# A change to a kernel

A Trainium2 kernel in raw Bass. Each change is traced through the code before it is run; then its result is given, and at the end why.

## The inputs

The reference program's inputs, by name, type and shape:

~~~text
L0_attn_x: float32 [2, 1024, 128]
L0_attn_Wg_w: float32 [128, 128]
L0_attn_Wg_b: float32 [128]
L0_attn_Wr_w: float32 [128, 128]
L0_attn_Wr_b: float32 [128]
L0_attn_Wk_w: float32 [128, 128]
L0_attn_Wk_b: float32 [128]
L0_attn_Wv_w: float32 [128, 128]
L0_attn_Wv_b: float32 [128]
L0_attn_Wo_w: float32 [128, 128]
L0_attn_Wo_b: float32 [128]
L0_attn_mg: float32 [128]
L0_attn_mr: float32 [128]
L0_attn_mk: float32 [128]
L0_attn_mv: float32 [128]
L0_attn_w: float32 [16, 8]
L0_attn_u: float32 [16, 8]
L0_ffn_Wqkv: float32 [6, 128, 3072]
L0_ffn_q_scale: float32 [6, 64]
L0_ffn_k_scale: float32 [6, 64]
L0_ffn_Wo: float32 [6, 1024, 128]
L0_ffn_ln_g: float32 [6, 128]
L0_ffn_ln_b: float32 [6, 128]
L0_ffn_W1: float32 [6, 128, 682]
L0_ffn_b1: float32 [6, 682]
L0_ffn_W2: float32 [6, 341, 128]
L0_ffn_b2: float32 [6, 128]
L0_c: float32 [2, 128]
L0_wmod: float32 [128, 768]
L1_attn_w_qkv: float32 [3072, 128]
L1_attn_w_out: float32 [128, 1024]
L1_attn_rel_bias: float32 [255, 16]
L1_ffn_gate_w: float32 [128, 8]
L1_ffn_w1: float32 [8, 128, 512]
L1_ffn_b1: float32 [8, 512]
L1_ffn_w2: float32 [8, 512, 128]
L1_ffn_b2: float32 [8, 128]
L1_c: float32 [2, 128]
L1_wmod: float32 [128, 768]
~~~

## The kernel

This version passes the check below. Parts that the changes do not touch are left out, as marked.

~~~python
from contextlib import ExitStack
import concourse.bass as bass
import concourse.mybir as mybir
F32 = mybir.dt.float32
BF16 = mybir.dt.bfloat16
F32R = mybir.dt.float32r
U32 = mybir.dt.uint32
ALU = mybir.AluOpType
ACT = mybir.ActivationFunctionType
AX = mybir.AxisListType
P = 128
B = 2
N = 1024
TOK = B * N
CH = 512
# ... lines 16 to 40 left out
        bank = whole.enter_context(nc.psum_tensor("bank", [P, 8, CH], F32))
# ... lines 42 to 56 left out
def time_mixing_and_local(nc, A, sb, sem, bank, ident, mean_w, eps, x_main, h_in, h_mid, mod, gate_a):
# ... lines 58 to 63 left out
    with ExitStack() as ctx:
# ... lines 65 to 98 left out
        att, att_t = prob, prob_t
# ... lines 100 to 115 left out
        S = type("S", (), sems)
# ... lines 117 to 133 left out
        def last_rows(t, u):
            return rows(last_flat(t, u), len(batches(u)))
# ... lines 136 to 152 left out
        def rows(t, n):
            return t.rearrange("p (a k) -> p a k", a=n)
        wmod = rows(v_tok[:, :, :, :].rearrange("p a b n -> p (a b n)")[:, 0:2 * 6 * P], 2)
        tm_w = rows(w_1[:, 1, 0:5 * P], 5)
        group_mean_w, g_center, g_mix = (w_2[:, 1, i, :] for i in range(3))
        stat = rows(prob[:, :, :, :, :].rearrange("p a h b k -> p (a h b k)"), NCH)
        mixed = v[:, :, :, :, :].rearrange("p r w h d -> p (r w h d)").rearrange("p (r i n) -> p r i n", r=2, i=4)
        diff, key = (rows(q_t[:, i, :, :].rearrange("p h t -> p (h t)"), 2) for i in range(2))
        acc = rows(prob_t[:, :, :, :].rearrange("p r h t -> p (r h t)"), NCH)
        kv = rows(w_o[:, 1, :, :].rearrange("p h t -> p (h t)"), 2)
        gates = mixed[:, :, 3, :]
        g_stat = stat
        last_stat = rows(w_o[:, 0, :, :].rearrange("p h t -> p (h t)"), 2)
# ... lines 166 to 194 left out
        def wait_place(eng, k):
            if k >= WS:
                layer, j = (k - WS) // WCH, (k - WS) % WCH
                g = SLOTS * layer + SLOTS - 1
                if j < 4:
                    eng.wait_ge(S.proj, 4 * g + j + 1)
                else:
                    eng.wait_ge(S.v_proj, 2 * g + j - 4 + 1)
        uses = {}
        for i in STEPS:
# ... lines 205 to 211 left out
            if live(i - 2):
                uses["att", i - 2, 0] = len(uses)
                uses["att", i - 2, 1] = len(uses)
# ... lines 215 to 221 left out
            if even(i, 6) is not None:
# ... lines 223 to 225 left out
            if even(i, 5) is not None:
# ... lines 227 to 233 left out
        def wait_free(eng, *use):
# ... lines 235 to 238 left out
            if kind == "turn":
                eng.wait_ge(S.turn_out, 4 * of + j + 1)
            elif kind == "qk":
                eng.wait_ge(S.proj_out, 4 * of + j + 1)
            elif kind == "att":
                eng.wait_ge(S.att_out, 2 * of + j + 1)
            elif kind == "v":
                eng.wait_ge(S.v_out, 2 * of + j + 1)
            elif kind == "prob":
                eng.wait_ge(S.prob_out, 2 * of + j + 1)
            elif kind == "out":
                eng.wait_ge(S.out_done, of + 1)
            elif kind == "up":
                eng.wait_ge(S.hidden, FB * of + j + 1)
            else:
                eng.wait_ge(S.ff_out, of + 1)
# ... lines 255 to 260 left out
        def wait_layer(eng, layer):
            eng.wait_ge(s_layer[layer % 2], 64 * (layer // 2 + 1))
        with nc.Block(no_gpsimd_drain=True) as blk:
            @blk.sync
            def _(sp):
# ... lines 266 to 354 left out
                for i in STEPS:
# ... lines 356 to 359 left out
                    if even(i, -5) is not None and even(i, -5) >= 2:
# ... lines 361 to 367 left out
                    if even(i, 3) is not None:
# ... lines 369 to 392 left out
            def _(pool):
# ... lines 394 to 417 left out
                def rotate(g, a):
# ... lines 419 to 432 left out
                    pool.tensor_tensor(qr[:, g % 2, half], qr[:, g % 2, half], t_sin[:, :], ALU.add).then_inc(S.rotated, 1)
# ... lines 434 to 436 left out
                def add_bias(n):
# ... lines 438 to 440 left out
                    pool.tensor_scalar(piece(x_main, n), piece(x_main, n), bias_gated[:, n % 2:n % 2 + 1], None, ALU.add)\
# ... lines 442 to 456 left out
                pool.tensor_tensor(half_b[:, :, :], ident[:, 0:64].unsqueeze(1).to_broadcast([P, 2, 64]),
                                   ident[:, 64:P].unsqueeze(1).to_broadcast([P, 2, 64]), ALU.add).then_inc(S.cast, 1)
# ... lines 459 to 485 left out
                for i in STEPS:
# ... lines 487 to 492 left out
                    if c is not None and c >= 2:
# ... lines 494 to 503 left out
                    if c is not None and c >= 2:
                        scale_tables(c)
            @blk.tensor
            def _(pe):
# ... lines 508 to 530 left out
                def scores(g):
# ... lines 532 to 540 left out
                    for par in range(2):
                        f = slice(64 * par, 64 * par + 64)
                        if has_look(g):
                            pe.matmul(bank[:, score_bank(g, par), :], half_b[f, :, :].rearrange("p a k -> p (a k)"), mask[f, :],
                                      start=True, stop=False, skip_group_check=True)
                        else:
                            pe.matmul(bank[:, score_bank(g, par), :].rearrange("p (a k) -> p a k", a=PAIRS), ident_b[:, :],
                                      mask_first[:, :].unsqueeze(1).to_broadcast([P, PAIRS, HD]), start=True, stop=False,
                                      skip_group_check=True)
                    for hp in range(PAIRS):
                        for w in range(WPB):
                            for par in range(2):
                                f = slice(64 * par, 64 * par + 64)
                                mm = pe.matmul(bank[WIN * w:WIN * w + WIN, score_bank(g, par), hp * HD:(hp + 1) * HD],
                                               q_t[f, g % 2, hp, WIN * w:WIN * w + WIN],
                                               k_t[f, g % 2, hp, WIN * w:WIN * w + 2 * WIN],
                                               start=False, stop=True, skip_group_check=True)
# ... lines 558 to 583 left out
                def turn_att(g, n):
                    if n == 0:
                        pe.wait_ge(S.av_out, 2 * (g + 1))
                    wait_free(pe, "att", g, n)
                    for i in range(4):
                        mm = pe.transpose(bank[:, turn_bank("att", g, n), i * P:(i + 1) * P],
                                          att[:, g % 2, 4 * n + i, :, :].rearrange("p a d -> p (a d)"), ident[:, :])
# ... lines 591 to 772 left out
                for i in STEPS:
# ... lines 774 to 791 left out
                    if even(i, 5) is not None:
# ... lines 793 to 808 left out
                    if even(i, 6) is not None:
# ... lines 810 to 822 left out
                    if even(i, 5) is not None:
# ... lines 824 to 827 left out
                    if even(i, 4) is not None and i != ALL + 2:
# ... lines 829 to 837 left out
            def _(act):
                def split_high(k):
                    act.wait_ge(s_w[k % 2], 16 * (k // 2 + 1))
                    wait_place(act, k)
                    act.copy(w_high[:, k % WS, :], w_raw[:, k % 2, :]).then_inc(S.w_high, 1)
                def empty_qk(g, j):
# ... lines 844 to 847 left out
                    act.copy(qk[:, g % 2, j * CH:(j + 1) * CH], bank[:, turn_bank("qk", g, j), :]).then_inc(S.proj_out, 1)
# ... lines 849 to 854 left out
                def stage_high(c):
                    act.wait_ge(s_x[c % 2], 32 * (c // 2 + 1))
                    act.wait_ge(S.v_proj, 4 * (c - 1))
                    act.copy(x_high[:, c % 2, :, :], x_s[:, c % 2, :, :]).then_inc(S.staged_high, 1)
# ... lines 859 to 869 left out
                def empty_v(g, par):
# ... lines 871 to 873 left out
                    act.copy(v_tok[:, g % 2, par, :], bank[:, turn_bank("v", g, par), :]).then_inc(S.v_out, 1)
                def empty_turned(g, j):
# ... lines 876 to 887 left out
                    act.copy(dst, src).then_inc(S.turn_out, 1)
                def empty_prob(g, n):
# ... lines 890 to 892 left out
                    act.copy(prob_t[:, g % 2, 4 * n:4 * n + 4, :].rearrange("p h t -> p (h t)"),
                             bank[:, turn_bank("prob", g, n), :]).then_inc(S.prob_out, 1)
                def empty_att(g, n):
                    act.wait_ge(S.att_turned, 2 * g + n + 1)
                    act.copy(att_t[:, g % 2, 4 * n:4 * n + 4, :].rearrange("p h t -> p (h t)"),
                             bank[:, turn_bank("att", g, n), :]).then_inc(S.att_out, 1)
# ... lines 899 to 1037 left out
                for i in STEPS:
# ... lines 1039 to 1048 left out
                    if live(i - 2):
                        empty_att(i - 2, 0)
                        empty_att(i - 2, 1)
                    if even(i, 5) is not None:
# ... lines 1053 to 1056 left out
                    if live(i - 1) and even(i - 1, 5) is not None:
# ... lines 1058 to 1060 left out
                    if even(i, 5) is not None:
# ... lines 1062 to 1081 left out
                    if even(i, -4) is not None and even(i, -4) >= 2:
                        stage_high(even(i, -4))
                    if live(i) and even(i, 5) is None:
# ... lines 1085 to 1091 left out
                    if even(i, 5) is not None:
# ... lines 1093 to 1115 left out
                    if even(i, 4) is not None:
# ... lines 1117 to 1121 left out
            def _(dve):
                def sum_squares(g):
# ... lines 1124 to 1126 left out
                    dve.tensor_reduce(ssq[:, g % 2, :], qr[:, g % 2, :].rearrange("p (h d) -> p h d", d=HD), AX.X, ALU.add)\
# ... lines 1128 to 1156 left out
                def sum_probs(g):
# ... lines 1158 to 1161 left out
                    dve.tensor_reduce(r, prob[:, g % 2, :, :, :].rearrange("p h a k -> p (h a) k"), AX.X, ALU.add)\
# ... lines 1163 to 1165 left out
                def norm_att(g, par):
# ... lines 1167 to 1170 left out
                    dve.tensor_tensor(att[:, g % 2, :, par, :],
                                      bank[:, value_bank(g, par), :].rearrange("p (h d) -> p h d", d=HD),
                                      r.to_broadcast([P, PAIRS, HD]), ALU.mult).then_inc(S.av_out, 1)
                def add_residual(g):
                    dve.wait_ge(S.out, g + 1)
                    dve.tensor_tensor(tokens(h_mid, g), tokens(h_in, g), bank[:, turn_bank("out", g, 0), 0:BLK],
                                      ALU.add).then_inc(S.out_done, 1)
# ... lines 1178 to 1186 left out
                def hidden(c, j):
                    n, m = FB * c + j, FROWS[j]
                    dve.wait_ge(S.gated, n + 1)
                    dve.scalar_tensor_tensor(out=f_hid[0:m, j, :], in0=bank[0:m, turn_bank("up", c, j), PAIR:2 * PAIR],
                                             scalar=lvec[0:m, c // BLOCKS % 2, 3 + j:4 + j], in1=f_gate[0:m, j, :],
                                             op0=ALU.add, op1=ALU.mult).then_inc(S.hidden, 1)
                def finish(c):
# ... lines 1194 to 1196 left out
                    dve.scalar_tensor_tensor(out=block(h_in, c),
                                             in0=bank[:, turn_bank("down", c, 0), 0:PAIR].rearrange("p (b t) -> p b t", b=B),
                                             scalar=lvec[:, c // BLOCKS % 2, 2:3], in1=block(h_mid, c),
                                             op0=ALU.add, op1=ALU.add).then_inc(S.ff_out, 1)
# ... lines 1201 to 1203 left out
                def modulation(la):
                    scales, g, a = mod[:, la, 1::3, :], mod[:, la, 2::3, :], gate_a[:, la, :, :]
                    dve.wait_ge(T.mod_out, la + 1)
                    dve.tensor_scalar(scales, scales, 1.0, None, ALU.add).then_inc(T.mod, 1)
                    dve.tensor_scalar(a, g, 0.0, 2.0, ALU.is_ge, ALU.mult).then_inc(T.gate_steps, 1)
                    dve.wait_ge(T.gate_steps, 3 * la + 1)
                    dve.tensor_scalar(a, a, -1.0, None, ALU.add).then_inc(T.gate_steps, 1)
# ... lines 1211 to 1214 left out
                def first_scale(n):
# ... lines 1216 to 1221 left out
                    dve.tensor_scalar(piece(h_mid, n, PAD), stat[:, n, :], mod[:, 0, 0, n % 2:n % 2 + 1], None, ALU.add)\
# ... lines 1223 to 1234 left out
                def mix(n, i, used):
# ... lines 1236 to 1238 left out
                    dve.scalar_tensor_tensor(out=mixed[:, n % 2, i, :], in0=diff[:, n % 2, :], scalar=vec[:, share:share + 1],
                                             in1=piece(h_mid, n, PAD, 1), op0=ALU.mult, op1=ALU.add).then_inc(T.mix, 1)
                def keys_values(n):
# ... lines 1242 to 1245 left out
                    dve.scalar_tensor_tensor(out=kv[:, n % 2, :], in0=bank[:, VALUE[n], :], scalar=vec[:, 3:4], in1=key[:, n % 2, :],
                                             op0=ALU.add, op1=ALU.mult).then_inc(T.kv, 1)
                def scan(n):
# ... lines 1249 to 1253 left out
                    dve.tensor_tensor_scan(acc[:, n, :], decay[:, 1:2].to_broadcast([P, CH]), kv[:, n % 2, :],
                                           0.0 if n < 2 else acc[:, n - 2, CH - 1:CH], ALU.mult, ALU.add).then_inc(T.scan, 1)
                def receive(n):
                    dve.wait_ge(T.scan, n + 1)
                    dve.scalar_tensor_tensor(out=kv[:, n % 2, :], in0=kv[:, n % 2, :], scalar=vec[:, 10:11], in1=acc[:, n, :],
                                             op0=ALU.mult, op1=ALU.add).then_inc(T.wkv, 1)
                    dve.wait_ge(T.wkv, n + 1)
                    dve.wait_ge(T.proj_r, n + 1)
                    dve.scalar_tensor_tensor(out=kv[:, n % 2, :], in0=bank[:, RECEIVE[n], :], scalar=vec[:, 1:2], in1=kv[:, n % 2, :],
                                             op0=ALU.add, op1=ALU.mult).then_inc(T.rw, 1)
                def add_logs(n):
                    dve.wait_ge(T.g_ln, n + 1)
                    dve.wait_ge(T.log, n + 1)
                    dve.scalar_tensor_tensor(out=g_stat[:, n, :], in0=g_stat[:, n, :], scalar=0.5, in1=gates[:, n % 2, :],
                                             op0=ALU.mult, op1=ALU.add).then_inc(T.sum, 1)
# ... lines 1269 to 1271 left out
                def add_output(n):
# ... lines 1273 to 1276 left out
                    dve.scalar_tensor_tensor(out=piece(x_main, n), in0=bank[:, OUTPUT[n], :], scalar=mod[:, 0, 2, n % 2:n % 2 + 1],
                                             in1=piece(x_main, n), op0=ALU.mult, op1=ALU.add).then_inc(T.x, 1)
# ... lines 1279 to 1282 left out
                def last_sum(u):
                    dve.wait_ge(S.ff_out, CHUNKS - (4, 4, 2, 1, 0)[u])
                    for n, b in enumerate(batches(u)):
                        x = last_part(x_main, u)[:, n, :]
                        dve.scalar_tensor_tensor(out=x, in0=last_part(h_in, u, PAD)[:, n, :], scalar=mod[:, 0, 5, b:b + 1], in1=x,
                                                 op0=ALU.mult, op1=ALU.add).then_inc(S.last_x, 1)
# ... lines 1289 to 1350 left out
                for i in STEPS:
# ... lines 1352 to 1361 left out
                    if live(i - 1) and even(i - 1, 5) is None:
                        sum_probs(i - 1)
                    if even(i, 5) is not None:
# ... lines 1365 to 1367 left out
                    if live(i - 1) and even(i - 1, 5) is not None:
# ... lines 1369 to 1379 left out
                    if even(i, 6) is not None:
# ... lines 1381 to 1389 left out
                        shift_scores(i, 1)
                    if live(i + 2):
                        sum_squares(i + 2)
                    if i == -1:
                        add_output(3)
                    if even(i, 5) is not None:
                        for j in range(FB):
                            hidden(even(i, 5), j)
                    if live(i - 1):
                        norm_att(i - 1, 0)
                    if i == ALL + 3:
                        last_scale(2)
                    if live(i - 2) and i - 2 < ALL - 1:
                        add_residual(i - 2)
                    if live(i - 1):
                        norm_att(i - 1, 1)
                dve.wait_ge(S.ff_out, CHUNKS)
        nc.all_engine_barrier(sems_to_clear=range(min(numbers), max(numbers) + 1))
def full_attention(nc, A, sb, sem, bank, ident, h_in, h_mid, padded, x_chunk, mod):
    QB = N // P
    PER = B * QB
    UNITS = PAIRS * PER
    HALVES = PAIRS * B
    UPP = 4
    OUTS = N // 256
    KB = N // 32
    KBS = KB // QB
    JW = 256
    JPH = 12
    SCALE = HD ** -0.5
    with ExitStack() as ctx:
        def buf(name, shape, dt=F32):
            return sb(f"fa_{name}", shape, dt, ctx=ctx)
        anti_in = buf("anti_in", [P, P])
        anti = buf("anti", [P, P], F32R)
        w_out = buf("w_out", [P, 2, P])
        w = buf("w", [P, 2, 3, P])
        rel = buf("rel", [P, 2, 2 * P])
        rel_high = buf("rel_high", [P, 2, 2 * P], F32R)
        rel_low = buf("rel_low", [P, 2, 2 * P], F32R)
        qk_high = buf("qk_high", [P, 2, B, N], F32R)
        qk_low = buf("qk_low", [P, 2, B, N], F32R)
        raw = buf("raw", [P, 4, JW])
        v_tok = buf("v_tok", [P, QB, P])
        v = buf("v", [P, 2, KB, P])
        neg_max = buf("neg_max", [P, 2, 2])
        row_sum = buf("row_sum", [P, 2, QB, 3])
        inv_sum = buf("inv_sum", [P, 32])
        inv_t = buf("inv_t", [P, 32])
        inv_kept = nc.dram_tensor("inv_kept", (2 * QB, P), F32, kind="Internal").ap()
        inv_all = buf("inv_all", [P, N])
        prob = buf("prob", [P, 2, 2, N])
        prob_t = buf("prob_t", [P, 2, QB, QB, P])
        att_t = buf("att_t", [P, 2, N])
        y = buf("y", [P, 2, JW])
        names = ("load w_even w_odd w_scaled wo_even wo_odd rel_in rel rel_high rel_low anti proj raw high low v_tok v scores negmax probs turned cleared sums inv inv_t "
                 "inv_kept inv_in av att att_sum att_t out y x").split()
        sems = {n: sem(f"s_fa_{n}", ctx) for n in names}
        S = type("S", (), sems)
        numbers = [s.num for s in sems.values()]
        s_w = (S.w_even, S.w_odd)
        s_wo = (S.wo_even, S.wo_odd)
        JOBS = ((1, 0), (1, 1), (1, 2), (1, 3), (0, 0), (0, 1), (2, 0), (2, 1), (2, 2), (2, 3), (0, 2), (0, 3))
        LOWS = [j for j in range(JPH) if JOBS[j][0] < 2]
        VALUES = [j for j in range(JPH) if JOBS[j][0] == 2]
        def lows_done(half, n):
            return len(LOWS) * half + n
        def jobs_at(u):
            half, first = u // QB + 1, (0, 1, 1, 3)[u % UPP]
            if half >= HALVES:
                return []
            first += JPH * half + 6 * (u % QB // UPP)
            return [first + n for n in range((1, 0, 2, 3)[u % UPP])]
        def outs_at(u):
            half = u // QB - (3 if u % QB == 1 else 2)
            first = OUTS * half + (2 if u % QB == 1 else 0)
            return [first, first + 1] if u % UPP == 1 and 0 <= half < HALVES else []
        def weighed_at(u):
            half = u // QB - 1
            return half if 0 <= half < HALVES else None
        def att_done(u):
            return 2 * (u // QB - 1) + u % QB // UPP + 1
# ... lines 1472 to 1478 stand in the diff
            half, i = j // JPH, j % JPH
            if i in LOWS:
                eng.wait_ge(S.raw, lows_done(half, LOWS.index(i) + 1))
            else:
                eng.wait_ge(S.v_tok, len(VALUES) * half + VALUES.index(i) + 1)
        def wait_emptied(eng, u):
            if u < 0:
                wait_job_emptied(eng, JPH - 1)
                return
            for j in jobs_at(u)[-1:]:
# ... lines 1489 to 1502 stand in the diff
            @block.sync
            def _(sp):
                def load_w(p):
                    if p >= 2:
                        sp.wait_ge(S.proj, JPH * 2 * (p - 1))
                    sp.dma_start(w[:, p % 2, :, :], A["fa_w"][p]).then_inc(s_w[p % 2], 16)
                def load_w_out(p):
                    if p >= 2:
                        sp.wait_ge(S.out, OUTS * B * (p - 1))
                    sp.dma_start(w_out[:, p % 2, :], A["fa_wout"][p]).then_inc(s_wo[p % 2], 16)
                def load_rel(p):
                    if p >= 1:
                        sp.wait_ge(S.rel_low, p)
                    sp.dma_start(rel[:, :, :], A["fa_rel"][p]).then_inc(S.rel_in, 16)
                def place_v(half):
                    sp.wait_ge(S.v_tok, len(VALUES) * (half + 1))
                    if half >= 2:
                        sp.wait_ge(S.av, QB * (half - 1))
                    blocks = v[:, half % 2, :, :].rearrange("p (t i) d -> p t i d", i=4)
                    for i in range(4):
                        for a in range(4):
                            exponents = 3 * (QB * half - 1) + 4 * i + a
# ... lines 1525 to 1528 left out
                def widen_inverse(half):
# ... lines 1530 to 1532 left out
                    for a in range(4):
                        sp.dma_start(inv_kept[:, 32 * a:32 * a + 32], inv_t[32 * a:32 * a + 2 * QB, :]).then_inc(S.inv_kept, 16)
# ... lines 1535 to 1537 left out
                    for par in range(2):
                        kept = inv_kept[QB * par:QB * par + QB, :].rearrange("(o u) q -> o (u q)", o=1)
# ... lines 1540 to 1547 left out
                for half in range(1, HALVES):
# ... lines 1549 to 1555 left out
                        load_w_out(half // 2)
                widen_inverse(HALVES - 1)
                sp.wait_ge(S.load, 16)
                sp.wait_ge(S.inv_kept, 64 * HALVES)
                sp.wait_ge(S.inv_in, 32 * HALVES)
                for r in range(2):
                    sp.wait_ge(s_w[r], 16 * PAIRS // 2)
                    sp.wait_ge(s_wo[r], 16 * PAIRS // 2)
                sp.wait_ge(S.rel_in, 16 * PAIRS)
                sp.wait_ge(S.v, 256 * HALVES)
            @block.gpsimd
            def _(pool):
                def make_low(j):
                    half, i = j // JPH, j % JPH
                    kind, part = JOBS[i]
                    cols = slice(JW * part, JW * part + JW)
                    n = lows_done(half, LOWS.index(i))
                    pool.wait_ge(S.high, n + 1)
                    pool.tensor_tensor(qk_low[:, kind, half % 2, cols], raw[:, n % 4, :],
                                       qk_high[:, kind, half % 2, cols].bitcast(F32), ALU.subtract).then_inc(S.low, 1)
                def split_rel(p):
                    pool.wait_ge(S.rel_high, p + 1)
                    pool.tensor_tensor(rel_low[:, :, :], rel[:, :, :], rel_high[:, :, :].bitcast(F32), ALU.subtract)\
                        .then_inc(S.rel_low, 1)
                def divide(half):
                    pool.wait_ge(S.att, 2 * half + 2)
                    pool.tensor_tensor(att(1), att(0), att(1), ALU.add).then_inc(S.att_sum, 1)
                    pool.wait_ge(S.att_sum, half + 1)
                    pool.wait_ge(S.inv_in, 32 * (half + 1))
                    if half >= 2:
                        pool.wait_ge(S.out, OUTS * (half - 1))
                    pool.tensor_tensor(att_t[:, half % 2, :].rearrange("p (u a r) -> p a u r", u=QB, a=4),
                                       att(1).rearrange("p a (u r) -> p a u r", u=QB),
                                       inv_all[:, :].rearrange("p (u a r) -> p a u r", u=QB, a=4),
                                       ALU.mult).then_inc(S.att_t, 1)
                def add(n):
                    pool.wait_ge(S.y, n + 1)
                    c = n // 2 % NCH
                    if n >= 2 * NCH:
                        pool.wait_ge(S.x, n - 2 * NCH + 1)
                    x = x_chunk(c)[:, n % 2 * JW:n % 2 * JW + JW]
                    pool.tensor_tensor(x, x, y[:, n % 2, :], ALU.add).then_inc(S.x, 1)
                for i in LOWS:
                    make_low(i)
                for u in STEPS:
                    for n in outs_at(u):
                        add(n)
                    for j in jobs_at(u):
                        if j % JPH in LOWS:
                            make_low(j)
                    if u % QB == QB - 1 and weighed_at(u) is not None:
                        divide(weighed_at(u))
                    if u % PER == 3 and u // PER < PAIRS:
                        split_rel(u // PER)
                pool.wait_ge(S.x, OUTS * HALVES)
            @block.tensor
            def _(pe):
                def job(j, start):
                    half, i = j // JPH, j % JPH
                    kind, part = JOBS[i]
                    b = half % 2
                    if 4 <= j < JPH:
                        wait_job_emptied(pe, j - 4)
                    o = job_bank(j)
                    if i == 0:
                        pe.wait_ge(S.w_scaled, half // 2 + 1)
                    lo = PAD + part * JW
                    if kind < 2:
                        mm = pe.matmul(o, w[:, half // 2 % 2, kind, :], h_in[:, b, lo:lo + JW], start=start, stop=True,
                                       skip_group_check=True)
                    else:
                        for t in range(2):
                            mm = pe.matmul(o[:, t * P:(t + 1) * P], h_in[:, b, lo + t * P:lo + (t + 1) * P],
                                           w[:, half // 2 % 2, 2, :], start=start, stop=True, skip_group_check=True)
                    mm.then_inc(S.proj, 1)
                def scores(u):
                    half, qb = u // QB, u % QB
# ... lines 1633 to 1638 left out
                    for part in range(2):
                        near = qb >= 6 and part == 0
                        k = slice(part * CH, (part + 1) * CH)
                        if u >= 1:
                            pe.wait_ge(S.probs, 3 * (u - 1) + 2 + part)
                        for n, (ql, kl) in enumerate(((qk_high, qk_high), (qk_high, qk_low), (qk_low, qk_high))):
                            for par in range(2):
                                f = slice(HD * par, HD * par + HD)
                                mm = pe.matmul(bank[:, 2 * par + part, :], ql[f, 0, b, q], kl[f, 1, b, k],
                                               start=n == 0, stop=n == 2 and not near)
                        if near:
                            if qb == 6:
                                pe.wait_ge(S.rel_low, u // PER + 1)
                                pe.wait_ge(S.anti, 1)
                            cols = slice(P, 2 * P) if qb == 6 else slice(0, 2 * P)
                            for n, r in enumerate((rel_high, rel_low)):
                                for par in range(2):
                                    mm = pe.matmul(bank[:, 2 * par, 0:P * (qb - 5)], anti[:, :], r[:, par, cols],
                                                   start=False, stop=n == 1)
                    mm.then_inc(S.scores, 1)
                def weigh_v(half, t):
                    if t == 0:
                        pe.wait_ge(S.turned, 2 * QB * (half + 1))
                        pe.wait_ge(S.v, 256 * (half + 1))
                    for i in range(KBS):
                        kb, cols = KBS * t + i, slice(32 * i, 32 * i + 32)
                        for a in range(4):
                            rows = slice(32 * a, 32 * a + 32)
                            for par in range(2):
                                d = slice(HD * par, HD * par + HD)
                                p = prob_t[rows, par, t, :, cols] if half % 2 else prob_t[rows, par, :, t, cols]
                                mm = pe.matmul(bank[d, 4 + a, 0:JW].rearrange("p (u r) -> p u r", u=QB),
                                               v[rows, half % 2, kb, d], p, start=kb % (KB // 2) == 0,
                                               stop=kb % (KB // 2) == KB // 2 - 1, skip_group_check=True)
                    mm.then_inc(S.av, 1)
                def project_out(n, start):
                    half = n // OUTS
                    pair = half // B
                    pe.wait_ge(S.att_t, half + 1)
                    if n % (OUTS * B) == 0:
                        pe.wait_ge(s_wo[pair % 2], 16 * (pair // 2 + 1))
                    pe.matmul(out_bank(n), w_out[:, pair % 2, :], att_t[:, half % 2, n % OUTS * JW:n % OUTS * JW + JW],
                              start=start, stop=True, skip_group_check=True).then_inc(S.out, 1)
                for j in range(6):
                    job(j, True)
                scores(0)
                for j in range(6, JPH):
                    job(j, True)
                for u in STEPS:
                    s, half = u % UPP, weighed_at(u)
# ... lines 1689 to 1700 stand in the diff
                        for j in jobs_at(u):
                            job(j, fresh)
            @block.scalar
            def _(act):
                def scale_w(p):
                    act.wait_ge(s_w[p % 2], 16 * (p // 2 + 1))
                    act.activation(w[:, p % 2, 0, :], w[:, p % 2, 0, :], ACT.Copy, scale=SCALE).then_inc(S.w_scaled, 1)
                def empty_job(j):
                    half, i = j // JPH, j % JPH
                    part = JOBS[i][1]
                    if half == 0:
                        act.wait_ge(S.proj, j + 1)
                    if i in LOWS:
                        n = lows_done(half, LOWS.index(i))
                        if n >= 4:
                            act.wait_ge(S.low, n - 3)
                        act.copy(raw[:, n % 4, :], job_bank(j)).then_inc(S.raw, 1)
                    else:
                        if half >= 1 and part == 0:
                            act.wait_ge(S.v, 256 * half)
                        act.copy(v_tok[:, 2 * part:2 * part + 2, :].rearrange("p t d -> p (t d)"), job_bank(j))\
                           .then_inc(S.v_tok, 1)
                def round_job(j):
                    half, i = j // JPH, j % JPH
                    kind, part = JOBS[i]
                    if i in LOWS:
                        n = lows_done(half, LOWS.index(i))
                        act.wait_ge(S.raw, n + 1)
                        act.copy(qk_high[:, kind, half % 2, JW * part:JW * part + JW], raw[:, n % 4, :]).then_inc(S.high, 1)
                def exponent(u):
                    half = u // QB
                    if u % QB == 0 and half >= 2:
                        act.wait_ge(S.inv, half - 1)
                    sums = row_sum[:, half % 2, u % QB, :]
                    act.wait_ge(S.negmax, 2 * u + 1)
                    if u >= 2:
                        act.wait_ge(S.turned, 2 * (u - 2) + 1)
                    act.activation(prob[:, u % 2, 0, :], bank[:, 0:2, :].rearrange("p a n -> p (a n)"), ACT.Exp,
                                   bias=neg_max[:, u % 2, 0:1], accum_out=sums[:, 0:1]).then_inc(S.probs, 1)
                    act.wait_ge(S.negmax, 2 * u + 2)
                    if u >= 2:
                        act.wait_ge(S.turned, 2 * (u - 2) + 2)
                    for part in range(2):
                        act.activation(prob[:, u % 2, 1, CH * part:CH * part + CH], bank[:, 2 + part, :], ACT.Exp,
                                       bias=neg_max[:, u % 2, 1:2], accum_out=sums[:, 1 + part:2 + part]).then_inc(S.probs, 1)
                def empty_out(n):
                    if n >= 2:
                        act.wait_ge(S.x, n - 1)
                    b = n // 2 % NCH // 2
                    act.activation(y[:, n % 2, :], out_bank(n), ACT.Copy, scale=mod[:, 1, 2, b:b + 1])\
                       .then_inc(S.y, 1)
                def empty_att(half, part):
                    if half >= 1 and part == 0:
                        act.wait_ge(S.att_t, half)
                    act.copy(att(part), bank[:, 4:8, 0:JW]).then_inc(S.att, 1)
                def round_rel(p):
                    act.wait_ge(S.rel, 4 * (p + 1))
                    if p >= 1:
                        act.wait_ge(S.scores, PER * p)
                    act.copy(rel_high[:, :, :], rel[:, :, :]).then_inc(S.rel_high, 1)
                scale_w(0)
                for j in range(6):
                    empty_job(j)
                    round_job(j)
                exponent(0)
                for j in range(6, JPH):
                    empty_job(j)
                    round_job(j)
                for u in STEPS:
# ... lines 1770 to 1781 stand in the diff
                        act.wait_ge(S.load, 16)
                        act.copy(anti[:, :], anti_in[:, :]).then_inc(S.anti, 1)
                    if u % PER == 3 and u // PER < PAIRS:
                        round_rel(u // PER)
                    if u % PER == 6 and u // PER + 1 < PAIRS:
                        scale_w(u // PER + 1)
            @block.vector
            def _(dve):
                def ready_rel(p):
                    dve.wait_ge(S.rel_in, 16 * (p + 1))
                    for par in range(2):
                        dve.tensor_scalar(rel[:, par, 0:2 * P - 1], rel[:, par, 0:2 * P - 1], rel[:, par, 2 * P - 1:2 * P],
                                          None, ALU.subtract).then_inc(S.rel, 1)
                    dve.wait_ge(S.rel, 4 * p + 2)
                    for par in range(2):
                        dve.memset(rel[:, par, 2 * P - 1:2 * P], 0.0).then_inc(S.rel, 1)
                def maximum(u):
                    dve.wait_ge(S.scores, u + 1)
                    for par in range(2):
                        if u >= 2:
# ... lines 1802 to 1805 left out
                def turn(u):
                    half, j = u // QB, u % QB
                    if half >= 1:
                        dve.wait_ge(S.av, QB * (half - 1) + j + 1)
                    for par in range(2):
                        dve.wait_ge(S.probs, 3 * u + 1 + 2 * par)
                        if half % 2:
                            dve.transpose(prob_t[:, par, :, j, :], prob[:, u % 2, par, :].rearrange("p (g n) -> p g n", g=QB))\
# ... lines 1814 to 1817 left out
                def invert(half):
                    r = row_sum[:, half % 2, :, :]
                    dve.wait_ge(S.probs, 3 * QB * (half + 1))
                    dve.tensor_tensor(r[:, :, 1:2], r[:, :, 1:2], r[:, :, 2:3], ALU.add).then_inc(S.sums, 1)
# ... lines 1822 to 1824 left out
                    dve.reciprocal(inv_sum[:, 0:2 * QB].rearrange("p (a u) -> p u a", a=2), r[:, :, 0:2]).then_inc(S.inv, 1)
# ... lines 1826 to 1832 left out
                dve.memset(inv_sum[:, 2 * QB:32], 0.0).then_inc(S.cleared, 1)
                ready_rel(0)
                maximum(0)
                for u in STEPS:
# ... lines 1837 to 1840 left out
                    if u % QB == 0 and weighed_at(u) is not None:
                        invert(weighed_at(u))
                        turn_inverse(weighed_at(u))
# ... lines 1844 to 1846 left out
def experts(nc, A, sb, sem, bank, ident, mean_w, eps, h_in, x_main, mod, out):
    CHUNKS = EXPERTS * NCH
    with ExitStack() as ctx:
# ... lines 1850 to 1879 left out
        part = buf("part", [P, CH])
        acc = buf("acc", [P, NCH, CH])
        y = buf("y", [P, NCH, 4, P])
        names = ("center mean squared var ln rstd scaled h gate b2 b2_turned b2_out iota w1_even w1_odd w2_even w2_odd b1_even b1_odd h_high h_low w_high w_low logits logits_out top index "
                 "index_f diff exp wt pick cw cw_turned cw_t cw_kept cw_even cw_odd up gelu high_even high_odd hid_low down part added last done turned w_first "
                 "y out").split()
        S = type("S", (), {n: sem(f"s_ex_{n}") for n in names})
# ... lines 1887 to 1897 left out
        with nc.Block(no_gpsimd_drain=True) as block:
            @block.sync
            def _(sp):
# ... lines 1901 to 1908 left out
                def spread_weights(e):
                    if e >= 2:
                        sp.wait_ge(S.part, NCH * (e - 1))
# ... lines 1912 to 1926 left out
                rows = out.rearrange("b (t p) d -> p (b t) d", p=P)
                for c in range(NCH - 1):
                    sp.wait_ge(S.y, c + 1)
                    sp.dma_start(rows[:, 4 * c:4 * c + 4, :], y[:, c, :, :]).then_inc(S.out, 16)
                c = NCH - 1
                for i in range(2):
                    sp.wait_ge(S.y, NCH + i)
                    sp.dma_start(rows[:, 4 * c + 2 * i:4 * c + 2 * i + 2, :], y[:, c, 2 * i:2 * i + 2, :]).then_inc(S.out, 16)
# ... lines 1935 to 1962 left out
            def _(pe):
# ... lines 1964 to 1978 left out
                def down(n):
# ... lines 1980 to 1982 left out
                    if n >= 2:
                        pe.wait_ge(S.part, n - 1)
# ... lines 1985 to 2059 left out
            def _(act):
                def split_high(e):
# ... lines 2062 to 2065 left out
                    act.copy(w1_high[:, r, :], w1[:, r, :]).then_inc(S.w_high, 1)
# ... lines 2067 to 2069 left out
                    act.copy(w2_high[:, r, :, :], w2[:, r, :, :]).then_inc(S.w_high, 1)
                def gelu(n):
# ... lines 2072 to 2074 left out
                    for j in range(EFB):
# ... lines 2076 to 2080 left out
                        if j % 2 == 0:
# ... lines 2082 to 2084 left out
                            act.copy(hid_high[:, n % 2, j, :], hid[:, n % 2, j, :]).then_inc(S.high_even, 1)
                def empty_turned(c):
                    if c < NCH - 1:
                        act.wait_ge(S.turned, c + 1)
                        act.copy(y[:, c, :, :].rearrange("p t d -> p (t d)"), bank[:, 6 + c % 2, :]).then_inc(S.y, 1)
                        return
                    for i in range(2):
                        act.wait_ge(S.turned, c + 1 + i)
                        act.copy(y[:, c, 2 * i:2 * i + 2, :].rearrange("p t d -> p (t d)"),
# ... lines 2094 to 2103 left out
                def round_tokens(c):
                    act.wait_ge(S.h, c + 1)
                    act.copy(h_high[:, c, :], h_chunk(c)).then_inc(S.h_high, 1)
# ... lines 2107 to 2120 left out
                for n in range(CHUNKS):
                    gelu(n)
                    if n == 1:
                        for c in range(NCH):
                            act.wait_ge(S.cw_turned, c + 1)
                            act.copy(cw_t[:, c * CH:(c + 1) * CH], bank[0:EXPERTS, WEIGHT[c], :]).then_inc(S.cw_t, 1)
# ... lines 2127 to 2132 left out
            def _(dve):
                def route():
# ... lines 2135 to 2144 left out
                    for t in range(TB):
                        dve.max_index(top_i[:, t, :], top[:, t, :], logits[:, t, :]).then_inc(S.index, 1)
                    dve.wait_ge(S.index, TB)
                    dve.tensor_copy(top_f[:, :, :], top_i[:, :, :]).then_inc(S.index_f, 1)
                    dve.wait_ge(S.exp, 1)
                    dve.tensor_scalar(wt[:, 2, :], wt[:, 1, :], 1.0, None, ALU.add).then_inc(S.wt, 1)
# ... lines 2151 to 2167 left out
                    dve.tensor_tensor(cw[:, :, :], pick[:, 0, :, :], pick[:, 1, :, :], ALU.add).then_inc(S.cw, 1)
# ... lines 2169 to 2180 left out
                def weigh(n):
# ... lines 2182 to 2189 left out
                    dve.scalar_tensor_tensor(out=acc[:, c, :] if e == 0 else part[:, :], in0=bank[:, DOWN[n % 2], :],
                                             scalar=b2[:, e:e + 1], in1=cw_all[:, e % 2, c, :], op0=ALU.add, op1=ALU.mult)\
                       .then_inc(S.part, 1)
                    if e > 0:
                        dve.wait_ge(S.part, n + 1)
                        dve.tensor_tensor(acc[:, c, :], acc[:, c, :], part[:, :], ALU.add).then_inc(S.added, 1)
                def finish(c):
                    dve.wait_ge(S.added, CHUNKS - 2 * NCH + c + 1)
                    dve.scalar_tensor_tensor(out=acc[:, c, :], in0=acc[:, c, :], scalar=mod[:, 1, 5, c // 2:c // 2 + 1],
                                             in1=x_chunk(c), op0=ALU.mult, op1=ALU.add).then_inc(S.done, 1)
                def finish_ahead(c):
                    g = mod[:, 1, 5, c // 2:c // 2 + 1]
                    dve.wait_ge(S.added, CHUNKS - 2 * NCH)
                    dve.scalar_tensor_tensor(out=acc[:, c, :], in0=acc[:, c, :], scalar=g, in1=x_chunk(c), op0=ALU.mult,
                                             op1=ALU.add).then_inc(S.last, 1)
                    dve.tensor_scalar(cw_all[:, 1, c, :], cw_all[:, 1, c, :], g, None, ALU.mult).then_inc(S.last, 1)
                def weigh_last(c):
# ... lines 2207 to 2210 left out
                    for i in range(2):
                        o = slice(2 * P * i, 2 * P * i + 2 * P)
                        dve.scalar_tensor_tensor(out=part[:, o], in0=bank[:, DOWN[n % 2], o], scalar=b2[:, e:e + 1],
                                                 in1=cw_all[:, 1, c, o], op0=ALU.add, op1=ALU.mult).then_inc(S.part, 1)
                        dve.wait_ge(S.part, n + 1 + i)
                        dve.tensor_tensor(acc[:, c, o], acc[:, c, o], part[:, o], ALU.add).then_inc(S.done, 1)
                dve.tensor_tensor(center_w[:, :], ident[:, :], mean_w[:, :], ALU.subtract).then_inc(S.center, 1)
                def scale(c):
# ... lines 2219 to 2223 left out
                    dve.tensor_scalar(h_chunk(c), stat[:, c, :], mod[:, 1, 3, b:b + 1], None, ALU.add).then_inc(S.h, 1)
# ... lines 2225 to 2251 left out
    half = np.arange(0, HD, 2, dtype=f)
# ... lines 2253 to 2335 left out
~~~

## The check

Each version is built for the chip and then run in the instruction-level simulator with its race detector on. The run must end, and the outputs must be finite and agree with the reference within bounds. A version can fail by a data race, a semaphore race, a deadlock, NaN or inf, wrong values, a read of memory that it has not written, or a refusal by the build. The simulator fills memory that was never written with NaN and refuses most reads of bytes that still belong to an earlier tile.

## Change 1, to the kernel above

~~~diff
--- before.py
+++ after.py
@@ -1472,7 +1472,7 @@
         def att(part):
             return h_mid[:, part, PAD:PAD + N].rearrange("p (a n) -> p a n", a=4)
         def job_bank(j):
-            return bank[:, 4 + ((0, 2, 3, 0, 1, 2)[j % 6] if j >= JPH else j % 4), JW:2 * JW]
+            return bank[:, 4 + ((3, 2, 3, 0, 1, 2)[j % 6] if j >= JPH else j % 4), JW:2 * JW]
         def out_bank(n):
             return bank[:, 4 + n % 2, JW:2 * JW]
         def wait_job_emptied(eng, j):
@@ -1489,14 +1489,12 @@
                 wait_job_emptied(eng, j)
             for n in outs_at(u)[-1:]:
                 eng.wait_ge(S.y, n + 1)
-            if weighed_at(u) is not None and u % UPP == 3:
-                eng.wait_ge(S.att, att_done(u))
         def wait_filled(eng, u):
             for j in jobs_at(u)[-1:]:
                 eng.wait_ge(S.proj, j + 1)
             for n in outs_at(u)[-1:]:
                 eng.wait_ge(S.out, n + 1)
-            if weighed_at(u) is not None:
+            if weighed_at(u) is not None and u % UPP == 3:
                 eng.wait_ge(S.av, u - QB + 1)
         STEPS = range(UNITS + 2 * QB + 2)
         with nc.Block(no_gpsimd_drain=True) as block:
@@ -1689,12 +1687,16 @@
                     fresh = s in (0, 3) or half is None
                     if u + 1 < UNITS:
                         scores(u + 1)
-                    wait_emptied(pe, u - 1)
                     if s == 0:
+                        wait_emptied(pe, u - 2)
                         for j in jobs_at(u):
                             job(j, fresh)
+                        if half is not None and u > QB:
+                            pe.wait_ge(S.att, att_done(u - 1))
                     if half is not None:
                         weigh_v(half, u % QB)
+                    if s > 0:
+                        wait_emptied(pe, u - 1)
                     for n in outs_at(u):
                         project_out(n, fresh)
                     if s > 0:
@@ -1770,12 +1772,12 @@
                     if u + 1 < UNITS:
                         exponent(u + 1)
                     wait_filled(act, u)
+                    if u % UPP == 3 and weighed_at(u) is not None:
+                        empty_att(weighed_at(u), u % QB // UPP)
                     for n in outs_at(u):
                         empty_out(n)
                     for j in jobs_at(u):
                         empty_job(j)
-                    if u % UPP == 3 and weighed_at(u) is not None:
-                        empty_att(weighed_at(u), u % QB // UPP)
                     for j in jobs_at(u):
                         round_job(j)
                     if u == 2:
~~~

### Trace

1. The diff, hunk by hunk.
 - `job_bank`: for `j >= JPH`, the entry for `j % 6 == 0` goes from 0 to 3, so bank 4 becomes bank 7, columns `JW:2*JW`.
 - `wait_emptied`: the `S.att` wait at `u % UPP == 3` is removed.
 - `wait_filled`: the `S.av` wait is kept only at `u % UPP == 3`.
 - PE loop: at s=0, `wait_emptied(pe, u - 2)`, the job, then an `S.att` wait if `u > QB`, then `weigh_v`. At s>0, `weigh_v` comes before `wait_emptied(pe, u - 1)`.
 - ACT loop: `empty_att` moves ahead of `empty_out` and `empty_job`.

2. Schedule. QB=8 and UPP=4. `jobs_at` gives one job at s=0 (now bank 7), two at s=2 (banks 6, 7) and three at s=3 (banks 4, 5, 6). The outs at s=1 use banks 4 and 5. All of these use columns 256 to 511. `weigh_v` writes columns 0 to 255 of banks 4 to 7 for u = 8 to 135, and `empty_att` reads those columns.

3. Written bits. Could the new bank spoil a sum? At s=0 the job has `fresh` true and precedes `weigh_v`, whose first matmuls have `start=kb % (KB // 2) == 0`, at t=0 and 4. They clear the bits of banks 4 to 7. Outs at s=1 and jobs at s=2 with start=False find their columns clear and overwrite. At s=3 the starts in banks 4 to 6 come after the last matmul of the group. Clearing leaves data in place, so the values hold.

4. Overwriting of unread job bytes. Job 18 (u=4, bank 7) follows `wait_emptied(pe, 2)`, which covers job 14 in bank 7; jobs 15 to 17 are in banks 4 to 6. Job 24 (u=8) follows `wait_emptied(pe, 6)`, which covers job 20. The s=2 job in bank 7 comes after the s=1 wait for the s=0 job. Where the step before has a job, outs at s=1 follow a wait on a later ACT copy than those of banks 4 and 5. With u=0, `wait_emptied(pe, -2)` takes the `u < 0` branch. No bytes of a job are lost.

5. Overwriting of unread sums. At u=12 PE waits for `att_done(11)` = 1, and at u=16 for `att_done(15)` = 2, before `weigh_v` starts anew. `empty_att` itself follows `S.av >= u - QB + 1` at s=3. Byte order holds.

6. Cycle check. At u=12 PE needs `S.att` 1. ACT reaches it at step 11 after `exponent(12)`, whose scores PE issued at step 11, and after the jobs of step 11. Nothing there needs PE step 12. `empty_att(h, 0)` needs `att_t` from `divide(h-1)` at step 8h+7, as before. No cycle appears.

7. Is one bank shared in time by PE and ACT? The Trainium skill's PSUM page says that a TensorE write and a ScalarE read in one bank and quadrant collide even at disjoint columns, and that guarding must go by bank × quadrant. Take u=8: `wait_emptied(pe, u - 2)` covers step 6 only, and `u > QB` is false, so no `S.att` wait follows. `weigh_v(0, 0)` waits for `S.turned` 16 and `S.v` 256. Those come from the probabilities of unit 7 and the values of half 0. ACT's copies of jobs 21, 22 and 23 come after `exponent(8)` in step 7, so neither semaphore covers them. `scores(9)` waits for `S.probs` up to 27, which is `exponent(8)`, still before those copies. Hence ACT may read banks 4 to 6 while PE writes them on all 128 partitions.

8. The same step, other side. Job 24 fills bank 7 and raises `S.proj`. ACT's `wait_filled(act, 8)` now waits only for that, and `empty_job(24)` reads bank 7 while `weigh_v` of u=8 writes it. The removed `S.av` wait ordered this pair. At s=1, `weigh_v` again precedes the wait for this copy.

9. Remaining places. At u=12, `job` writes bank 7 before the `S.att` wait, beside `empty_att(0, 0)` reading `bank[:, 4:8, 0:JW]`. At s=1, 2 and 3, ACT's wait for an out or job implies `weigh_v` of that step, since matmuls complete in order. Yet `weigh_v` of the next step is not held behind the copies, so s=2 and s=3 collide too.

10. Weighing. Bytes, bits and progress hold. The bank order that the old `S.av` wait and the early `wait_emptied` gave is gone in every weighed step with jobs. First met is u=8: `weigh_v` against the copies of jobs 21 to 23 and 24. The forecast is a PSUM bank conflict; what speaks for a pass is only that all these pairs use disjoint columns.

Verdict before the run: it fails with a data race (chance of passing: 20 in 100).

### Result

The version failed with a data race.

~~~text
PsumBankConflict: PSUM bank conflict (core 0): PE WRITE(bank) and the earlier Activation READ(bank) both use PSUM bank 4, partitions 0-31, and nothing orders them: the earlier instruction is Activation instruction #2579 and engine PE is only synchronized with Activation instructions through #2578.
Prior Instruction I-43814 : ACT TensorCopy wait:S[s_fa_proj]>=24 out=[dt.float32@fa_v_tok_set+768:[[1024, 128], [1, 256]]] in=[dt.float32@bank_set+2304:[[4096, 128], [1, 256]]]  update:S[s_fa_v_tok]++1
Current Instruction I-37162 :  PE Matmult wait:S[s_fa_v]>=256 out=[dt.float32@bank_set+2048:[[4096, 64], [1, 256]]] in=[dt.float32@fa_prob_t_set:[[16384, 32], [1024, 8], [1, 32]], dt.float32@fa_v_set:[[8192, 32], [1, 64]]] start_tensor_calc=True stop_tensor_calc=False tile_size=(32, 64) tile_position=(0, 0) 
~~~

## Trying a fix

Step 7 found this fault. ACT #2579 copies job 23, whose table entry 0 is bank 4, columns from 256, into `v_tok` after `s_fa_proj` 24. At u=8 PE's `weigh_v(0, 0)` writes bank 4, partitions 0-31, after `s_fa_v` 256; `wait_emptied(pe, u - 2)` does not cover that copy. Steps 8 and 9 name the same slip elsewhere. At u=136 `half` is None, so the outs of u=137 also lack the `S.att` wait.

~~~diff
--- before.py
+++ after.py
@@ -1495,5 +1495,5 @@
             for n in outs_at(u)[-1:]:
                 eng.wait_ge(S.out, n + 1)
-            if weighed_at(u) is not None and u % UPP == 3:
+            if weighed_at(u) is not None and u % UPP in (0, 3):
                 eng.wait_ge(S.av, u - QB + 1)
         STEPS = range(UNITS + 2 * QB + 2)
@@ -1690,12 +1690,11 @@
                     if s == 0:
                         wait_emptied(pe, u - 2)
+                        if weighed_at(u - 1) is not None:
+                            pe.wait_ge(S.att, att_done(u - 1))
                         for j in jobs_at(u):
                             job(j, fresh)
-                        if half is not None and u > QB:
-                            pe.wait_ge(S.att, att_done(u - 1))
+                    wait_emptied(pe, u - 1)
                     if half is not None:
                         weigh_v(half, u % QB)
-                    if s > 0:
-                        wait_emptied(pe, u - 1)
                     for n in outs_at(u):
                         project_out(n, fresh)
~~~

Every `weigh_v` now follows the previous step's copies, and at s=0 ACT waits for `S.av` before it reads bank 7. The early job in bank 7 waits for `empty_att`, while the copies it may run beside use banks 4 to 6. At s=1 and s=2 `S.out` or `S.proj` already implies the weighing. ACT's step u-1 needs nothing that PE issues in step u, so a deadlock is unlikely. An ordering resting on left-out lines is the remaining risk. Chance of passing: 90 in 100.

The patched version passed the check.

The run confirms that the restored order satisfies the check; it was not run on a chip. The patch cures the fault and gives up `weigh_v` beside the previous step's copies; bank 7, the early job and the early `empty_att` stay. "copies job 23, whose table entry 0 is bank 4" is false: 23 % 6 is 5, bank 6; job 21 is the one in bank 4. No run tested the wait at u=136 alone.

## Why change 1 failed

In the passing kernel `wait_emptied(pe, u - 1)` stood before `weigh_v` and waited for job 23; ACT's FIFO order then covered job 21, the blamed read, too. The deciding rule is in the message and in the Trainium skill's PSUM page: two engines in one bank and quadrant collide even at disjoint columns. On a chip the overlap depends on timing (not run); if it occurs, the page reports error 1004 and mostly wrong reads.

The trace in hindsight. The forecast was right, by the true cause. Step 7 decided it, with `S.probs` 27 stopping short of the copies of step 7. The result settles the doubt left in step 10, that disjoint columns might save the pair: the checker counts the whole bank per quadrant. Steps 8 and 9 named further pairs that no run shows: job 24's copy beside `weigh_v`, and job 30 beside `empty_att(0, 0)`. In the patched version ACT's `S.av` wait at s=0 orders the first, and PE's `S.att` wait, now ahead of the job, orders the second. The trace did not look at u=136, where `half` is None and the changed code skips the `S.att` wait; the outs of u=137 could then meet the last `empty_att` in banks 4 and 5. Step 7 judged `scores(9)` without its left-out lines 1633 to 1638, which could hold a further wait; the message confirms that none reached by PE covers job 21.

To carry over. When matmuls are moved ahead of a wait, or a wait is moved back a step, list for each PSUM bank and quadrant every access by another engine that the old wait covered, disjoint columns included. Then check whether any wait still ahead of the matmul counts past those copies, in the first and last steps too.
